# Moving the output-projection weight scaling and hi/lo split from the prelude into the first chunk of the first batch, across ScalarE, VectorE and TensorE

A Trainium2 kernel in raw Bass, reviewed for correctness before it was run.

## The reference

~~~python
import numpy as np
import jax
import jax.numpy as jnp
def _softmax(x, axis=-1):
    return jax.nn.softmax(x, axis=axis)
def _gelu(x):
    return jax.nn.gelu(x, approximate=True)
def _silu(x):
    return jax.nn.silu(x)
def _sigmoid(x):
    return jax.nn.sigmoid(x)
def _layernorm(x, axis=-1, eps=1e-05):
    m = jnp.mean(x, axis=axis, keepdims=True)
    v = jnp.var(x, axis=axis, keepdims=True)
    return (x - m) / jnp.sqrt(v + eps)
def _scatter_add(tgt, idx, src, axis=0):
    return tgt.at[idx].add(src)
def _segment_sum(src, seg, n):
    return jax.ops.segment_sum(src, seg, n)
kernel_name = 'mk_seq_preln_d1_jaxref_r2_d8caa2'
def setup_inputs(seed: int=0):
    np.random.seed(seed)
    _w = jnp.asarray
    def _L0_attn_setup():
        import jax, jax.numpy as jnp
        import numpy as np
        EMBED_DIM = 512
        NUM_HEADS = 16
        HEAD_DIM = EMBED_DIM // NUM_HEADS
        FEATURE_EPS = 1e-06
        DEN_EPS = 1e-06
        key = jax.random.key(seed)
        k_x, k_qw, k_qb, k_ow, k_ob = jax.random.split(key, 5)
        b, l = (2, 1024)
        x = jax.random.normal(k_x, (b, l, EMBED_DIM), dtype=jnp.float32)
        s = 1.0 / np.sqrt(EMBED_DIM)
        qkv_w = jax.random.uniform(k_qw, (3 * EMBED_DIM, EMBED_DIM), minval=-s, maxval=s, dtype=jnp.float32)
        qkv_b = jax.random.uniform(k_qb, (3 * EMBED_DIM,), minval=-s, maxval=s, dtype=jnp.float32)
        out_w = jax.random.uniform(k_ow, (EMBED_DIM, EMBED_DIM), minval=-s, maxval=s, dtype=jnp.float32)
        out_b = jax.random.uniform(k_ob, (EMBED_DIM,), minval=-s, maxval=s, dtype=jnp.float32)
        return {'x': x, 'qkv_w': qkv_w, 'qkv_b': qkv_b, 'out_w': out_w, 'out_b': out_b}
    _L0_attn_in = _L0_attn_setup()
    def _L0_ffn_setup():
        import jax, jax.numpy as jnp
        import numpy as np
        EPS = 1e-05
        key = jax.random.key(seed)
        kx, kw, kb = jax.random.split(key, 3)
        B, S, K, N = (8, 4096, 512, 512)
        x = jax.random.normal(kx, (B, S, K), dtype=jnp.float32)
        W = jax.random.normal(kw, (N, K), dtype=jnp.float32) * 0.02
        weight_scale = jnp.maximum(jnp.max(jnp.abs(W), axis=1, keepdims=True) / 127.0, EPS)
        weight_int8 = jnp.clip(jnp.round(W / weight_scale), -128, 127).astype(jnp.int8)
        bias = jax.random.normal(kb, (N,), dtype=jnp.float32) * 0.01
        return {'x': x, 'weight_int8': weight_int8, 'weight_scale': weight_scale, 'bias': bias}
    _L0_ffn_in = _L0_ffn_setup()
    _d = {'L0_attn_x': _L0_attn_in['x'], 'L0_attn_qkv_w': _L0_attn_in['qkv_w'], 'L0_attn_qkv_b': _L0_attn_in['qkv_b'], 'L0_attn_out_w': _L0_attn_in['out_w'], 'L0_attn_out_b': _L0_attn_in['out_b'], 'L0_ffn_weight_int8': _L0_ffn_in['weight_int8'], 'L0_ffn_weight_scale': _L0_ffn_in['weight_scale'], 'L0_ffn_bias': _L0_ffn_in['bias']}
    _x0 = _d['L0_attn_x']
    _d['L0_attn_x'] = jax.random.normal(jax.random.fold_in(jax.random.key(seed), 1), (8, 1024, 512), dtype=_x0.dtype)
    del _x0
    return _d
def reference(L0_attn_x, L0_attn_qkv_w, L0_attn_qkv_b, L0_attn_out_w, L0_attn_out_b, L0_ffn_weight_int8, L0_ffn_weight_scale, L0_ffn_bias):
    def _L0_attn_ref(x, qkv_w, qkv_b, out_w, out_b):
        import jax, jax.numpy as jnp
        import numpy as np
        EMBED_DIM = 512
        NUM_HEADS = 16
        HEAD_DIM = EMBED_DIM // NUM_HEADS
        FEATURE_EPS = 1e-06
        DEN_EPS = 1e-06
        b, l, e = x.shape
        qkv = (x @ qkv_w.T + qkv_b).reshape(b, l, 3, NUM_HEADS, HEAD_DIM)
        qkv = jnp.transpose(qkv, (2, 0, 3, 1, 4))
        q, k, v = (qkv[0], qkv[1], qkv[2])
        q = jax.nn.relu(q) + FEATURE_EPS
        k = jax.nn.relu(k) + FEATURE_EPS
        kv = jnp.cumsum(jnp.einsum('bhld,bhle->bhlde', k, v), axis=2)
        k_cum = jnp.cumsum(k, axis=2)
        num = jnp.einsum('bhld,bhlde->bhle', q, kv)
        den = jnp.maximum(jnp.einsum('bhld,bhld->bhl', q, k_cum)[..., None], DEN_EPS)
        out = num / den
        out = jnp.transpose(out, (0, 2, 1, 3)).reshape(b, l, e)
        return out @ out_w.T + out_b
    def _L0_ffn_ref(x, weight_int8, weight_scale, bias):
        import jax, jax.numpy as jnp
        import numpy as np
        EPS = 1e-05
        B, S, K = x.shape
        x2 = x.reshape(-1, K)
        x_scale = jnp.maximum(jnp.abs(x2).max() / 127.0, EPS)
        x_int8 = jnp.clip(jnp.round(x2 / x_scale), -128, 127).astype(jnp.int8)
        acc_i32 = jax.lax.dot_general(x_int8, weight_int8.T, dimension_numbers=(((1,), (0,)), ((), ())), preferred_element_type=jnp.int32)
        out = acc_i32.astype(jnp.float32) * x_scale * weight_scale.T
        out = out + bias
        return out.reshape(B, S, -1)
    x = L0_attn_x
    x = x + _L0_attn_ref(_layernorm(x, axis=-1), L0_attn_qkv_w, L0_attn_qkv_b, L0_attn_out_w, L0_attn_out_b)
    x = x + _L0_ffn_ref(_layernorm(x, axis=-1), L0_ffn_weight_int8, L0_ffn_weight_scale, L0_ffn_bias)
    return x
_drawn_inputs = setup_inputs
def setup_inputs(seed=0):
    import zlib
    import numpy as np
    out = dict(_drawn_inputs(seed))
    spreads = {}
    factors = {'L0_attn_qkv_b': 3.677, 'L0_ffn_bias': 6.282}
    for name, (base, spread) in spreads.items():
        noise = np.random.default_rng([zlib.crc32(name.encode()), seed]).standard_normal(out[name].shape)
        drawn = base * np.exp(spread * noise) if base else spread * noise
        out[name] = jnp.asarray(drawn.astype(out[name].dtype))
    for name, factor in factors.items():
        out[name] = (out[name] * factor).astype(out[name].dtype)
    return out
~~~

## The kernel before

This version passed the check below.

Parts that the change does not touch are left out, as marked.

~~~python
from contextlib import ExitStack
import numpy as np
import concourse.bass as bass
from concourse import mybir
ALU = mybir.AluOpType
ACT = mybir.ActivationFunctionType
AX = mybir.AxisListType
F32 = mybir.dt.float32
F32R = mybir.dt.float32r
BF16 = mybir.dt.bfloat16
F16 = mybir.dt.float16
I8 = mybir.dt.int8
I32 = mybir.dt.int32
P = 128
LN_EPS = 1e-05
FEATURE_EPS = 1e-06
DEN_EPS = 1e-06
SCALE_EPS = 1e-05
INT8_MAX = 127.0
SMALLEST = 1e-30
SCALE_FLOOR = 1e-20
EXPONENT_BITS = 0x7F800000
ROUND_MAGIC = 12582912.0
def build(nc, x, qkv_wt, qkv_b, qk_b, out_wt, out_b, ffn_wt, ffn_scale, ffn_bias, out):
    B, L, E = x.shape
    HEADS = 16
    D = E // HEADS
    EC = E // P
    CHUNK = P
    CB = L // CHUNK
    GROUP = 2
    GT = GROUP * CHUNK
    N = B * CB
    HG = HEADS // 4
    QK = 2 * HG
    VW = D + 1
    HB = HEADS // 2
    AHEAD = 2 * GROUP
    STACK_DMAS = 3 * 4
    LN_STEPS = 5
    WEIGHT_STEPS = 5
    FEATURE_STEPS = 10
    POWER_STEPS = 14
    OUT_STEPS = 6
    X_TOP = 2.0 ** 4
    W_TOP = 2.0 ** 10
    QK_TOP = X_TOP * W_TOP
    V_TOP = X_TOP * W_TOP
    OUT_TOP = 2.0 ** 10
    SCORE_TOP = 2.0 ** 13
    SCORE_FACTOR = SCORE_TOP / (D * QK_TOP ** 2)
    x_t = x.rearrange("b (c p) e -> (b c) p e", p=P)
    out_t = out.rearrange("b (c p) e -> (b c) p e", p=P)
    x1_spill = nc.dram_tensor("x1_spill", (N, P, E), F32, kind="Internal").ap()
    def tile_of(dram, n):
        return dram[n] if isinstance(n, int) else dram[bass.ds(n, 1)].rearrange("a p e -> (a p) e")
    with ExitStack() as top:
        def sem(name):
            return top.enter_context(nc.semaphore(name))
        def buf(stack, name, shape, dt=F32):
            return stack.enter_context(nc.sbuf_tensor(name, shape, dt))
# ... lines 62 to 68 left out
        RING = 2 * CB
# ... lines 70 to 143 left out
        with ExitStack() as one:
# ... lines 145 to 209 left out
            def bank(name, shape):
                return one.enter_context(nc.psum_tensor(name, shape, F32))
# ... lines 212 to 216 left out
            UNITS = [[("xt", 0)] + [("qk", i) for i in range(2, QK)],
# ... lines 218 to 230 left out
            def _(sp):
# ... lines 232 to 237 left out
                for c in range(GROUP, AHEAD):
                    load_x(c)
                sp.dma_start(wo_stage, out_wt.rearrange("(c p) n -> p c n", p=P)).then_inc(wo_loaded, 16)
                for c in range(AHEAD, CB):
                    load_x(c)
# ... lines 243 to 245 left out
                def stack_parts(b, g, kq):
                    units = slice(kq * HG, (kq + 1) * HG)
                    for s, part in (((0, qk_hi), (1, qk_hi), (2, qk_lo)), ((0, qk_hi), (2, qk_hi), (1, qk_lo)))[kq]:
                        sp.wait_ge(qk_hi_done if part is qk_hi else qk_lo_done,
                                   upto(b, GROUP * g, QK // GROUP, (kq + 1) * HG))
                        for r in range(4):
# ... lines 252 to 258 left out
                def body(b, first, last):
                    for c in range(CB):
                        if first and c == 1:
                            sp.wait_ge(wo_lo_done, 1)
                        if not (last and c // GROUP + 1 >= CB // GROUP):
                            stack_parts(b, c // GROUP + 1, c % GROUP)
# ... lines 265 to 269 left out
                def move_x(b, c, first, last):
# ... lines 271 to 275 left out
                    p = (c - 1) % CB
                    sp.wait_ge(x1_stored[p], (b if c == 0 else b + 1) * 16)
                    sp.wait_ge(x1_read, upto(b, c - 1))
                    sp.dma_start(xs[:, p, :], tile_of(x_t, b * CB + (c - 1 + CB))).then_inc(x_loaded[p], 16)
# ... lines 280 to 283 left out
            def _(pool):
# ... lines 285 to 305 left out
                def split_values(b, c):
                    at = (slice(None), (c // GROUP) % 2, c % GROUP)
                    pool.wait_ge(v_hi_done, upto(b, c))
                    pool.tensor_tensor(v_lo[at], v1[at], v_hi[at], ALU.subtract).then_inc(v_lo_done, 1)
                add_eps(0, 0)
                for c in range(GROUP, AHEAD):
# ... lines 312 to 314 left out
                def body(b, first, last):
                    for c in range(CB):
                        for r in range(4):
                            pool.wait_ge(sc_low, upto(b, c, 4, r + 1))
                            pool.nop(nofuse=True)
                            for am in (am_hi, am_lo):
                                ins = pool.affine_select(out=am[:, r, :, :], in_=am[:, r, :, :], compare_op=ALU.is_ge,
                                                         fill=0.0, base=0, pattern=[[0, HG], [1, CHUNK]],
                                                         channel_multiplier=-1)
                            ins.then_inc(masked, 1)
                        if not (last and c >= CB - AHEAD):
                            add_bias(b, c + AHEAD)
# ... lines 327 to 335 left out
            def _(pe):
                last_user = [None, None]
                def take_bank(b, kind, c, i):
                    n = unit_bank[(kind, c % GROUP if kind == "xt" else i)]
                    if last_user[n]:
# ... lines 341 to 343 left out
                        elif was == "qk":
                            pe.wait_ge(qk_done, upto(b, wc, QK // GROUP, wi + 1))
                        else:
                            pe.wait_ge(v_done, upto(b, wc))
                    last_user[n] = (kind, c, i)
# ... lines 349 to 373 left out
                def project(b, g, u):
                    (project_qk if u[0] == "qk" else project_v)(b, g, u[1])
                def place(c):
                    return (c // GROUP) % 2, slice(c % GROUP * P, (c % GROUP + 1) * P)
                def scores(b, c, r, first):
                    par, at = place(c)
                    if r == 0:
                        n = b * (CB // GROUP) + c // GROUP + 1
                        pe.wait_ge(stacked[0], n * STACK_DMAS * 16)
                        pe.wait_ge(stacked[1], n * STACK_DMAS * 16)
                    if not (first and c == 0 and r < 2):
                        pe.wait_ge(sc_low, upto(b, c, 4, r - 1))
                    for g in range(HG):
                        h = r * HG + g
                        mm = pe.matmul(sc[:, r % 2, g, :], stack[0:3 * D, par, 0, h, at], stack[0:3 * D, par, 1, h, at],
                                       start=True, stop=True)
                    mm.then_inc(sc_ready, 1)
                def transpose_attn(b, c):
                    pe.wait_ge(attn_ready, upto(b, c))
                    if c % CB < CB - 1:
                        pe.wait_ge(kn_copied, upto_inner(b, c))
                    for i in range(EC):
                        mm = pe.transpose(misc[:, i * P:(i + 1) * P],
                                          attn[:, 4 * i:4 * i + 4, :].rearrange("p h d -> p (h d)"), ident[:, :])
                    mm.then_inc(at_ready, 1)
                def project_out(b, c):
                    pe.wait_ge(at_lo_done, upto(b, c))
                    terms = [(k, wp, xp) for k in range(EC) for wp, xp in ((wo_hi, at_hi), (wo_lo, at_hi), (wo_hi, at_lo))]
                    for n, (k, wp, xp) in enumerate(terms):
                        mm = pe.matmul(misc[:, :], xp[:, k, :], wp[:, k, :], start=(n == 0), stop=(n == len(terms) - 1))
                    mm.then_inc(op_ready, 1)
                def transpose_keys(b, c, first):
                    par, at = place(c)
                    if not (first and c == 0):
                        pe.wait_ge(x1_ready, upto(b, c - 1))
                    for g in range(HG):
                        mm = pe.transpose(misc[:, g * P:(g + 1) * P], k_t[:, par, g, at], ident[:, :])
                    mm.then_inc(kn_ready, 1)
                def outputs(b, c, half, first):
                    par, at = place(c)
                    if not (first and c == 0):
                        pe.wait_ge(attn_ready, upto(b, c - 1))
                    if half == 0:
                        pe.wait_ge(v_lo_done, upto(b, c))
                        pe.wait_ge(masked, upto(b, c, 4))
                    clear = True
                    if c > 0:
                        pe.wait_ge(s_updated, upto_inner(b, c - 1, 2, half + 1))
                        for i in range(2):
                            g = 2 * half + i
                            pe.matmul(o[:, half, i * 4 * VW:(i + 1) * 4 * VW], q_t[:, par, g, at],
                                      state[:, g, :, :].rearrange("p h w -> p (h w)"),
                                      start=clear, stop=False, skip_group_check=True)
                            clear = False
                    for n in range(HB):
                        h = half * HB + n
                        for am, vp in ((am_hi, v_hi), (am_hi, v_lo), (am_lo, v_hi)):
                            mm = pe.matmul(o[:, half, n * VW:(n + 1) * VW], am[:, h % 4, h // 4, :],
                                           vp[:, par, c % GROUP, h, :], start=clear,
                                           stop=(n == HB - 1 and am is am_lo), skip_group_check=True)
                            clear = False
# ... lines 435 to 461 left out
                for i in range(QK):
                    if i % HG == 0:
                        pe.wait_ge(w_lo_done, 1 + i // HG)
                    if i == HG:
                        for c in range(GROUP, AHEAD):
                            transpose_x(0, c)
                        pe.wait_ge(sums_read, 3)
                    project_qk(0, 0, i, None if i < 2 else first_banks[i])
                pe.wait_ge(w_lo_done, 3)
                for j in range(GROUP):
# ... lines 472 to 479 left out
                def body(b, first, last):
# ... lines 481 to 483 left out
                    for c in range(CB):
# ... lines 485 to 500 left out
                        if first and c == 1:
                            pe.wait_ge(wo_lo_done, 1)
                        if not (first and c == 0):
                            project_out(b, c - 1)
# ... lines 505 to 520 left out
            def _(act):
# ... lines 522 to 527 left out
                def ln_root(b, g):
                    act.wait_ge(ln_var, b * (CB // GROUP) + g + 1)
                    act.activation(sq[:, :], ve[:, :], ACT.Sqrt).then_inc(ln_sqrt, 1)
                def split_x(b, c):
                    act.wait_ge(xt_ready, upto(b, c))
                    act.activation(xt_hi[:, (c // GROUP) % 2, :, c % GROUP * P:(c % GROUP + 1) * P],
                                   unit[:, unit_bank[("xt", c % GROUP)], :].rearrange("p (c n) -> p c n", c=EC),
                                   ACT.Copy).then_inc(xt_hi_done, 1)
                def features(b, g, i, src=None):
                    f = (i + HG) % QK
                    act.wait_ge(qk_ready, upto(b, GROUP * g, QK // GROUP, i + 1))
                    if src is None:
                        src = unit[:, unit_bank[("qk", i)], :]
                    act.activation((k_t if i < HG else q_t)[:, g % 2, i % HG, :], src[:, 0:GT], ACT.Relu,
                                   bias=qk_bias_scaled[:, f:f + 1]).then_inc(qk_done, 1)
                def split_qk(b, g, units):
                    for i in units:
                        if i < HG:
                            act.wait_ge(qk_done, upto(b, GROUP * g, QK // GROUP, i + 1))
                            act.activation(qk_hi[:, i, :], k_t[:, g % 2, i, :], ACT.Identity, bias=eps_scaled[:, 1:2]
                                           ).then_inc(qk_hi_done, 1)
                        else:
                            act.wait_ge(q_eps_done, upto(b, GROUP * g, HG // GROUP, i - HG + 1))
                            act.activation(qk_hi[:, i, :], q_t[:, g % 2, i - HG, :], ACT.Copy).then_inc(qk_hi_done, 1)
                def split_values(b, c):
                    act.wait_ge(v_done, upto(b, c))
                    act.activation(v_hi[:, (c // GROUP) % 2, c % GROUP, :, :], v1[:, (c // GROUP) % 2, c % GROUP, :, :],
                                   ACT.Copy).then_inc(v_hi_done, 1)
                def copy_scores(b, c, r, first):
                    if r == 0 and not (first and c == 0):
                        act.wait_ge(o_ready, upto(b, c - 1, 2))
                    act.wait_ge(sc_ready, upto(b, c, 4, r + 1))
                    act.activation(am_hi[:, r, :, :], sc[:, r % 2, :, :], ACT.Copy, scale=SCORE_FACTOR).then_inc(sc_copied, 1)
                def split_attn(b, c):
                    act.wait_ge(at_ready, upto(b, c))
                    act.activation(at_hi[:, :, :], misc[:, :].rearrange("p (c n) -> p c n", c=EC),
                                   ACT.Copy).then_inc(at_hi_done, 1)
                ln_root(0, 0)
                act.wait_ge(w_loaded[0], 16)
# ... lines 567 to 571 left out
                act.wait_ge(sums_read, 3)
                act.activation(bounds[:, 0:3], sums[:, 0:3], ACT.Sqrt, scale=2.0 * E * 1.01).then_inc(bounds_ready, 1)
                act.wait_ge(power_step, WEIGHT_STEPS)
                for n in (1, 0, 2):
                    act.activation(w_hi[:, :, n * E:(n + 1) * E], stage[:, :, n * E:(n + 1) * E], ACT.Copy,
                                   scale=w_scale[:, n:n + 1]).then_inc(w_hi_done, 1)
                act.wait_ge(power_step, FEATURE_STEPS)
                features(0, 0, 0)
                split_qk(0, 0, (0,))
                ln_root(0, 1)
                for i in range(1, HG):
                    features(0, 0, i, first_banks[i])
                    split_qk(0, 0, (i,))
                for c in range(GROUP, AHEAD):
                    split_x(0, c)
                features(0, 0, HG, first_banks[HG])
                for i in range(HG + 1, QK):
                    features(0, 0, i, first_banks[i])
                    split_qk(0, 0, (i - 1,))
                split_qk(0, 0, (QK - 1,))
                act.wait_ge(w_lo_done, 3)
                act.wait_ge(qk_hi_done, QK)
                for s in (0, 2):
                    for r in range(4):
                        act.dma_start(stack[s * D:(s + 1) * D, 0, 1, r * HG:(r + 1) * HG, :],
                                      qk_hi[r * D:(r + 1) * D, HG:QK, :]).then_inc(stacked[1], 16)
                act.wait_ge(wo_loaded, 16)
                act.activation(wo_squares, wo_stage, ACT.Square).then_inc(wo_squared, 1)
                for j in range(GROUP):
                    split_values(0, j)
                ln_root(0, 2)
                for i in range(2):
                    features(0, 1, i)
                act.wait_ge(wo_sums_read, 1)
                act.activation(wo_bound[:, :], sums[:, 3:4], ACT.Sqrt, scale=1.01).then_inc(wo_bound_ready, 1)
                act.wait_ge(out_step, OUT_STEPS)
                act.activation(wo_hi[:, :, :], wo_stage, ACT.Copy, scale=wo_scale[:, 0:1]).then_inc(wo_hi_done, 1)
                act.wait_ge(pool_consts, 5)
                act.activation(ident_bf[:, :], ident[:, :], ACT.Copy).then_inc(ffn_w_ready, 1)
                def body(b, first, last):
                    for c in range(CB):
                        if not (last and c >= CB - AHEAD):
                            split_x(b, c + AHEAD)
                        more = not (last and c // GROUP + 1 >= CB // GROUP)
                        todo = [(g, u[1]) for g, u in projections_of(c, last) if u[0] == "qk"]
                        def next_features(n):
                            for g, i in todo[:n]:
                                features(b, g, i)
                            del todo[:n]
                        copy_scores(b, c, 0, first)
                        copy_scores(b, c, 1, first)
                        if not (first and c == 0):
                            split_attn(b, c - 1)
                        if more:
                            split_qk(b, c // GROUP + 1, (6, 7) if c % GROUP == 1 else (0, 1))
                        if c % GROUP == 0:
                            next_features(2)
                        copy_scores(b, c, 2, first)
                        copy_scores(b, c, 3, first)
                        if more and c % GROUP == 0:
                            split_qk(b, c // GROUP + 1, (2, 3))
                        if c % GROUP == 0:
                            next_features(1)
                        if c % GROUP == 1 and not (last and c // GROUP + 3 >= CB // GROUP):
                            ln_root(b, c // GROUP + 3)
                        if more and c % GROUP == 1:
                            for j in range(GROUP):
                                split_values(b, c + 1 + j)
                        if c < CB - 1:
                            act.wait_ge(kn_ready, upto_inner(b, c))
                            act.activation(kn[:, :, :], misc[:, :].rearrange("p (g n) -> p g n", g=HG),
                                           ACT.Identity, bias=kn_eps[:, 0:1], scale=SCORE_FACTOR).then_inc(kn_copied, 1)
                        next_features(1)
                        next_features(len(todo))
                        if more and c % GROUP == 0:
                            split_qk(b, c // GROUP + 1, (4, 5))
                        if last and c == CB - 2:
                            act.dma_start(ffn_i8, ffn_wt.rearrange("(c p) n -> p c n", p=P)).then_inc(consts_loaded[6], 16)
                        if last and c == CB - 1:
                            act.wait_ge(consts_loaded[6], 16)
                            act.activation(ffn_w[:, :, :], ffn_i8.bitcast(I8), ACT.Copy).then_inc(ffn_w_ready, 1)
                batches(act, body)
                split_attn(B - 1, CB - 1)
            @block.vector
            def _(dve):
                def ln_moments(b, g, first):
                    for j in range(GROUP):
                        c = GROUP * g + j
                        dve.wait_ge(x_loaded[c % CB], (b + c // CB + 1) * 16)
                        dve.bn_stats(stats[:, j, :], xs[:, c % CB, :]).then_inc(ln_stats, 1)
                    for j in range(GROUP):
                        dve.wait_ge(ln_stats, upto(b, GROUP * g + j))
                        dve.nop(nofuse=True)
                        dve.bn_aggr(mv[:, j, :], stats[:, j, :]).then_inc(ln_mv, 1)
                    dve.wait_ge(ln_mv, upto(b, GROUP * g + 1))
                    dve.tensor_scalar(ve[:, :], mv[:, :, 1], LN_EPS, None, ALU.add).then_inc(ln_var, 1)
                def ln_normalise(b, g):
                    n = b * (CB // GROUP) + g
                    dve.wait_ge(ln_sqrt, n + 1)
                    dve.reciprocal(r0[:, :], sq[:, :]).then_inc(ln_step, 1)
                    dve.wait_ge(ln_step, n * LN_STEPS + 1)
                    dve.tensor_tensor(t0[:, :], r0[:, :], r0[:, :], ALU.mult).then_inc(ln_step, 1)
# ... lines 674 to 680 left out
                    for j in range(GROUP):
# ... lines 682 to 684 left out
                        dve.tensor_scalar(xn[:, j, :], xs[:, c % CB, :], mv[:, j, 0:1], rstd[:, j:j + 1],
                                          ALU.subtract, ALU.mult).then_inc(xn_ready, 1)
                def split_x(b, c):
                    par, at = (c // GROUP) % 2, slice(c % GROUP * P, (c % GROUP + 1) * P)
                    dve.wait_ge(xt_hi_done, upto(b, c))
                    dve.tensor_tensor(xt_lo[:, par, :, at], unit[:, unit_bank[("xt", c % GROUP)], :].rearrange("p (c n) -> p c n", c=EC),
                                      xt_hi[:, par, :, at], ALU.subtract).then_inc(xt_lo_done, 1)
                def finish_values(b, g, i):
                    dve.wait_ge(v_ready, upto(b, GROUP * g + i))
# ... lines 694 to 696 left out
                def split_qk(b, g, units):
                    for i in units:
                        dve.wait_ge(qk_hi_done, upto(b, GROUP * g, QK // GROUP, i + 1))
                        if i < HG:
                            dve.scalar_tensor_tensor(out=qk_lo[:, i, :], in0=k_t[:, g % 2, i, :], scalar=eps_scaled[:, 1:2],
                                                     in1=qk_hi[:, i, :], op0=ALU.add, op1=ALU.subtract).then_inc(qk_lo_done, 1)
                        else:
                            dve.tensor_tensor(qk_lo[:, i, :], q_t[:, g % 2, i - HG, :], qk_hi[:, i, :], ALU.subtract
                                              ).then_inc(qk_lo_done, 1)
                def split_scores(b, c, r):
                    dve.wait_ge(sc_copied, upto(b, c, 4, r + 1))
                    dve.scalar_tensor_tensor(out=am_lo[:, r, :, :], in0=sc[:, r % 2, :, :], scalar=SCORE_FACTOR,
                                             in1=am_hi[:, r, :, :], op0=ALU.mult, op1=ALU.subtract).then_inc(sc_low, 1)
                def split_attn(b, c):
                    dve.wait_ge(at_hi_done, upto(b, c))
                    dve.tensor_tensor(at_lo[:, :, :], misc[:, :].rearrange("p (c n) -> p c n", c=EC),
                                      at_hi[:, :, :], ALU.subtract).then_inc(at_lo_done, 1)
                def residual(b, c):
                    dve.wait_ge(op_ready, upto(b, c))
# ... lines 716 to 730 left out
                def den_max(b, c):
                    dve.wait_ge(o_ready, upto(b, c, 2))
                    dve.tensor_scalar(den[:, :, :], o[:, :, 0:HB * VW].rearrange("p a (h w) -> p a h w", w=VW)[:, :, :, D],
                                      den_eps[:, 0:1], None, ALU.max).then_inc(den_ready, 1)
                def den_reciprocal(b, c):
                    dve.wait_ge(den_ready, upto(b, c))
                    dve.reciprocal(rden[:, :, :], den[:, :, :]).then_inc(rden_ready, 1)
                def normalise(b, c, first):
                    if not (first and c == 0):
# ... lines 740 to 744 left out
                def add_to_state(b, c, half):
# ... lines 746 to 748 left out
                    for r in range(4):
                        own = state[D * r:D * (r + 1), 2 * half:2 * half + 2, r, :]
                        new = st[D * r:D * (r + 1), 0:8 * VW].rearrange("p (g h w) -> p g h w", g=2, h=4)[:, :, r, :]
                        if c == 0:
                            ins = dve.tensor_copy(own, new)
                        else:
                            ins = dve.tensor_tensor(own, new, own, ALU.add)
                    ins.then_inc(s_updated, 1)
                ln_moments(0, 0, True)
                ln_normalise(0, 0)
# ... lines 759 to 765 left out
                for n, src in enumerate(sum_banks):
                    dve.tensor_reduce(sums[:, n:n + 1], src, AX.X, ALU.max).then_inc(sums_read, 1)
                n = [0]
                def step(ins):
                    n[0] += 1
                    ins.then_inc(power_step, 1)
                    dve.wait_ge(power_step, n[0])
                dve.wait_ge(bounds_ready, 1)
                step(dve.tensor_scalar(largest[:, 0:2], bounds[:, 0:2], FEATURE_EPS, None, ALU.add))
                step(dve.tensor_scalar(largest[:, 2:3], bounds[:, 2:3], SMALLEST, None, ALU.max))
                step(dve.tensor_scalar(powers[:, :].bitcast(I32), largest[:, :].bitcast(I32), EXPONENT_BITS, None, ALU.bitwise_and))
                step(dve.reciprocal(inverse[:, :], powers[:, :]))
                step(dve.tensor_scalar(w_scale[:, :], inverse[:, :], W_TOP, None, ALU.mult))
                assert n[0] == WEIGHT_STEPS
                step(dve.tensor_scalar(qk_scale[:, :], inverse[:, 0:2], QK_TOP, None, ALU.mult))
                dve.wait_ge(consts_loaded[0], 16)
# ... lines 782 to 784 left out
                step(dve.tensor_scalar(kn_eps[:, :], eps_scaled[:, 1:2], SCORE_FACTOR, None, ALU.mult))
                assert n[0] == FEATURE_STEPS
                def split_weights(i, k):
                    dve.wait_ge(w_hi_done, i + 1)
                    dve.scalar_tensor_tensor(out=w_lo[:, :, k * E:(k + 1) * E], in0=stage[:, :, k * E:(k + 1) * E],
                                             scalar=w_scale[:, k:k + 1], in1=w_hi[:, :, k * E:(k + 1) * E],
                                             op0=ALU.mult, op1=ALU.subtract).then_inc(w_lo_done, 1)
                split_weights(0, 1)
                ln_moments(0, 1, True)
                split_weights(1, 0)
                ln_normalise(0, 1)
                split_qk(0, 0, (0,))
                split_weights(2, 2)
                split_qk(0, 0, (1,))
                step(dve.tensor_scalar(v_scale[:, :], inverse[:, 2:3], V_TOP, None, ALU.mult))
                step(dve.tensor_scalar(a_scale[:, :], inverse[:, 0:1], inverse[:, 1:2], SCORE_TOP / D, ALU.mult, ALU.mult))
                step(dve.tensor_scalar(den_eps[:, :], a_scale[:, :], DEN_EPS, None, ALU.mult))
                dve.wait_ge(consts_loaded[1], 16)
                step(dve.tensor_scalar(v_bias_scaled[:, :], v_bias[:, :], v_scale[:, 0:1], None, ALU.mult))
                assert n[0] == POWER_STEPS
                split_qk(0, 0, (2, 3))
                for c in range(GROUP, AHEAD):
                    split_x(0, c)
                split_qk(0, 0, (4, 5))
                dve.wait_ge(pool_consts, 5)
                finish_values(0, 0, 0)
                split_qk(0, 0, (6, 7))
                finish_values(0, 0, 1)
                ln_moments(0, 2, True)
                ln_normalise(0, 2)
                dve.wait_ge(wo_sums_ready, 1)
                dve.tensor_reduce(sums[:, 3:4], misc[:, :], AX.X, ALU.max).then_inc(wo_sums_read, 1)
                m = [0]
                def out_of(ins):
                    m[0] += 1
                    ins.then_inc(out_step, 1)
                    dve.wait_ge(out_step, m[0])
                dve.wait_ge(wo_bound_ready, 1)
                out_of(dve.tensor_scalar(wo_bound[:, :], wo_bound[:, :], SMALLEST, None, ALU.max))
                out_of(dve.tensor_scalar(wo_power[:, :].bitcast(I32), wo_bound[:, :].bitcast(I32), EXPONENT_BITS, None, ALU.bitwise_and))
                out_of(dve.reciprocal(wo_inverse[:, :], wo_power[:, :]))
                out_of(dve.tensor_scalar(wo_scale[:, :], wo_inverse[:, :], OUT_TOP, None, ALU.mult))
                out_of(dve.tensor_scalar(out_unscale[:, :], wo_power[:, :], 1.0 / OUT_TOP, None, ALU.mult))
                out_of(dve.tensor_scalar(out_unscale[:, :], powers[:, 2:3], out_unscale[:, 0:1], 1.0 / V_TOP, ALU.mult, ALU.mult))
                assert m[0] == OUT_STEPS
                dve.wait_ge(wo_hi_done, 1)
                dve.scalar_tensor_tensor(out=wo_lo[:, :, :], in0=wo_stage, scalar=wo_scale[:, 0:1], in1=wo_hi[:, :, :],
                                         op0=ALU.mult, op1=ALU.subtract).then_inc(wo_lo_done, 1)
                def body(b, first, last):
                    for c in range(CB):
                        g = c // GROUP + 1
                        more = not (last and g >= CB // GROUP)
                        next_ln = c % GROUP == 1 and not (last and g + 2 >= CB // GROUP)
                        if not (last and c >= CB - AHEAD):
                            split_x(b, c + AHEAD)
                        split_scores(b, c, 0)
                        split_scores(b, c, 1)
                        if not (first and c == 0):
                            split_attn(b, c - 1)
                        if more:
                            split_qk(b, g, (6, 7) if c % GROUP == 1 else (0, 1))
                        if more and c % GROUP == 1:
                            finish_values(b, g, 0)
                        split_scores(b, c, 2)
                        split_scores(b, c, 3)
                        if next_ln:
                            ln_moments(b, g + 2, first)
                        if more and c % GROUP == 1:
                            finish_values(b, g, 1)
                        if not (first and c == 0):
                            residual(b, c - 1)
                        if more and c % GROUP == 0:
                            split_qk(b, g, (2, 3))
                        if next_ln:
                            ln_normalise(b, g + 2)
                        if c % GROUP == 0 and not (first and c == 0):
                            x1_moments(b, c - 1)
                            if c == 0:
                                keep_stats(b - 1)
                        den_max(b, c)
                        den_reciprocal(b, c)
                        normalise(b, c, first)
                        if c < CB - 1:
                            add_to_state(b, c, 0)
                        if c % GROUP == 1 and not (last and c == CB - 1):
                            x1_moments(b, c - 1)
                        if c < CB - 1:
                            add_to_state(b, c, 1)
                        if more and c % GROUP == 0:
                            split_qk(b, g, (4, 5))
                batches(dve, body)
                split_attn(B - 1, CB - 1)
                x1_moments(B - 1, CB - 2)
                residual(B - 1, CB - 1)
                x1_moments(B - 1, CB - 1)
                keep_stats(B - 1)
        with ExitStack() as two:
            ROUNDS = N // RING
            DEEP = 4
            BIAS_STEPS = 6
            def seen(i, t):
# ... lines 886 to 918 left out
            tp = [two.enter_context(nc.psum_tensor(f"tp{i}", [P, 2 * EC, P], BF16)) for i in range(DEEP)]
            acc = [two.enter_context(nc.psum_tensor(f"acc{i}", [P, E], F32)) for i in range(DEEP)]
# ... lines 921 to 968 left out
            def _(pool):
# ... lines 970 to 975 left out
                pool.wait_ge(row_max_ready, 1)
                pool.partition_all_reduce(all_max[:, :], row_max[:, :], P, bass.bass_isa.ReduceOp.max).then_inc(all_max_ready, 1)
                def add_residual(i, t, first, last):
                    wait_x1(pool, i, t, last)
# ... lines 980 to 988 left out
            def _(pe):
# ... lines 990 to 1007 left out
                LAG = 2
# ... lines 1009 to 1017 left out
            def _(act):
                act.dma_start(fb_row[:, :], ffn_bias.partition_broadcast(P)).then_inc(consts_loaded[5], 16)
                act.dma_start(dq_row[:, :], ffn_scale.rearrange("n a -> (n a)").partition_broadcast(P)).then_inc(consts_loaded[4], 16)
                act.wait_ge(step2, 1)
                act.activation(sq_all[:, :], ve_all[:, :], ACT.Sqrt).then_inc(root_ready, 1)
                act.wait_ge(affine_ready, 2)
                def fetch(i, first):
                    if not first:
                        act.wait_ge(u_ready, seen(i, -1))
                    src = affine[:, i] if isinstance(i, int) else affine[:, bass.ds(i, 1)].rearrange("p a s c -> p (a s) c")
                    act.activation(cur[:, :, :], src, ACT.Copy).then_inc(cur_ready, 1)
                    act.wait_ge(cur_ready, i + 1)
                def scale_tile(i, t, first, last):
# ... lines 1031 to 1033 left out
                    act.activation(u[:, t % DEEP, :], tile_x1(t, last), ACT.Identity, bias=cur[:, 1, t:t + 1],
                                   scale=cur[:, 0, t:t + 1]).then_inc(u_ready, 1)
                def turn_out(i, t, first):
                    act.wait_ge(tp_ready, seen(i, t))
                    if not (first and t < DEEP):
                        act.wait_ge(acc_ready, seen(i, t - DEEP))
                    act.activation(xq_t[:, t % DEEP, :, :], tp[t % DEEP][:, 0:EC, :], ACT.Copy).then_inc(xq_t_ready, 1)
                OUT_LAG = 2
                def body(i, first, last):
# ... lines 1043 to 1051 left out
            def _(dve):
# ... lines 1053 to 1055 left out
                def after():
                    dve.wait_ge(step2, n[0])
                def step(ins):
                    n[0] += 1
                    ins.then_inc(step2, 1)
                dve.wait_ge(batch_stats, B)
                step(dve.tensor_scalar(ve_all[:, :], col(1), LN_EPS, None, ALU.add))
# ... lines 1063 to 1078 left out
                after()
                dve.tensor_reduce(row_max[:, :], absmax[:, :], AX.X, ALU.max).then_inc(row_max_ready, 1)
                dve.wait_ge(consts_loaded[4], 16)
                step(dve.tensor_scalar(is_zero[:, :], dq_row[:, :], 0.0, SCALE_FLOOR, ALU.is_equal, ALU.mult))
# ... lines 1083 to 1101 left out
                m = [0]
                def bias_of(ins):
                    m[0] += 1
                    ins.then_inc(bias_step, 1)
                    dve.wait_ge(bias_step, m[0])
                bias_of(dve.tensor_scalar(fb_left[:, :], fb_over_w[:, :], inv_scale[:, 0:1], None, ALU.mult))
# ... lines 1108 to 1125 left out
                BACK = 3
# ... lines 1127 to 1134 left out
def kernel(L0_attn_x, L0_attn_qkv_w, L0_attn_qkv_b, L0_attn_out_w, L0_attn_out_b, L0_ffn_weight_int8,
# ... lines 1136 to 1139 left out
    E = L0_attn_x.shape[-1]
# ... lines 1141 to 1152 left out
    ins = [nc.dram_tensor(name, a.shape, mybir.dt.from_np(a.dtype), kind="ExternalInput").ap() for name, a in arrays.items()]
    out = nc.dram_tensor("out", arrays["x"].shape, F32, kind="ExternalOutput").ap()
# ... lines 1155 to 1158 left out
~~~

## The change

The power-of-two scale for the output-projection weights, and their split into `wo_hi` and `wo_lo`, is not needed until the first `project_out` in chunk 1. The change takes this ScalarE/VectorE exchange out of the prelude, so the first chunk's scores can start sooner, and runs it once under `first and c == 0`. On ScalarE it follows the key copy, and on VectorE it becomes `scale_out()` after the second pair of query/key splits. TensorE now waits on `wo_sums_read` before the first key transposes reuse `misc`.

~~~diff
--- before.py
+++ after.py
@@ -403,9 +403,11 @@
                         mm = pe.matmul(misc[:, :], xp[:, k, :], wp[:, k, :], start=(n == 0), stop=(n == len(terms) - 1))
                     mm.then_inc(op_ready, 1)
                 def transpose_keys(b, c, first):
                     par, at = place(c)
-                    if not (first and c == 0):
+                    if first and c == 0:
+                        pe.wait_ge(wo_sums_read, 1)
+                    else:
                         pe.wait_ge(x1_ready, upto(b, c - 1))
                     for g in range(HG):
                         mm = pe.transpose(misc[:, g * P:(g + 1) * P], k_t[:, par, g, at], ident[:, :])
                     mm.then_inc(kn_ready, 1)
@@ -601,12 +603,8 @@
                     split_values(0, j)
                 ln_root(0, 2)
                 for i in range(2):
                     features(0, 1, i)
-                act.wait_ge(wo_sums_read, 1)
-                act.activation(wo_bound[:, :], sums[:, 3:4], ACT.Sqrt, scale=1.01).then_inc(wo_bound_ready, 1)
-                act.wait_ge(out_step, OUT_STEPS)
-                act.activation(wo_hi[:, :, :], wo_stage, ACT.Copy, scale=wo_scale[:, 0:1]).then_inc(wo_hi_done, 1)
                 act.wait_ge(pool_consts, 5)
                 act.activation(ident_bf[:, :], ident[:, :], ACT.Copy).then_inc(ffn_w_ready, 1)
                 def body(b, first, last):
                     for c in range(CB):
@@ -640,8 +638,13 @@
                         if c < CB - 1:
                             act.wait_ge(kn_ready, upto_inner(b, c))
                             act.activation(kn[:, :, :], misc[:, :].rearrange("p (g n) -> p g n", g=HG),
                                            ACT.Identity, bias=kn_eps[:, 0:1], scale=SCORE_FACTOR).then_inc(kn_copied, 1)
+                        if first and c == 0:
+                            act.wait_ge(wo_sums_read, 1)
+                            act.activation(wo_bound[:, :], sums[:, 3:4], ACT.Sqrt, scale=1.01).then_inc(wo_bound_ready, 1)
+                            act.wait_ge(out_step, OUT_STEPS)
+                            act.activation(wo_hi[:, :, :], wo_stage, ACT.Copy, scale=wo_scale[:, 0:1]).then_inc(wo_hi_done, 1)
                         next_features(1)
                         next_features(len(todo))
                         if more and c % GROUP == 0:
                             split_qk(b, c // GROUP + 1, (4, 5))
@@ -813,24 +816,25 @@
                 ln_moments(0, 2, True)
                 ln_normalise(0, 2)
                 dve.wait_ge(wo_sums_ready, 1)
                 dve.tensor_reduce(sums[:, 3:4], misc[:, :], AX.X, ALU.max).then_inc(wo_sums_read, 1)
-                m = [0]
-                def out_of(ins):
-                    m[0] += 1
-                    ins.then_inc(out_step, 1)
-                    dve.wait_ge(out_step, m[0])
-                dve.wait_ge(wo_bound_ready, 1)
-                out_of(dve.tensor_scalar(wo_bound[:, :], wo_bound[:, :], SMALLEST, None, ALU.max))
-                out_of(dve.tensor_scalar(wo_power[:, :].bitcast(I32), wo_bound[:, :].bitcast(I32), EXPONENT_BITS, None, ALU.bitwise_and))
-                out_of(dve.reciprocal(wo_inverse[:, :], wo_power[:, :]))
-                out_of(dve.tensor_scalar(wo_scale[:, :], wo_inverse[:, :], OUT_TOP, None, ALU.mult))
-                out_of(dve.tensor_scalar(out_unscale[:, :], wo_power[:, :], 1.0 / OUT_TOP, None, ALU.mult))
-                out_of(dve.tensor_scalar(out_unscale[:, :], powers[:, 2:3], out_unscale[:, 0:1], 1.0 / V_TOP, ALU.mult, ALU.mult))
-                assert m[0] == OUT_STEPS
-                dve.wait_ge(wo_hi_done, 1)
-                dve.scalar_tensor_tensor(out=wo_lo[:, :, :], in0=wo_stage, scalar=wo_scale[:, 0:1], in1=wo_hi[:, :, :],
-                                         op0=ALU.mult, op1=ALU.subtract).then_inc(wo_lo_done, 1)
+                def scale_out():
+                    m = [0]
+                    def out_of(ins):
+                        m[0] += 1
+                        ins.then_inc(out_step, 1)
+                        dve.wait_ge(out_step, m[0])
+                    dve.wait_ge(wo_bound_ready, 1)
+                    out_of(dve.tensor_scalar(wo_bound[:, :], wo_bound[:, :], SMALLEST, None, ALU.max))
+                    out_of(dve.tensor_scalar(wo_power[:, :].bitcast(I32), wo_bound[:, :].bitcast(I32), EXPONENT_BITS, None, ALU.bitwise_and))
+                    out_of(dve.reciprocal(wo_inverse[:, :], wo_power[:, :]))
+                    out_of(dve.tensor_scalar(wo_scale[:, :], wo_inverse[:, :], OUT_TOP, None, ALU.mult))
+                    out_of(dve.tensor_scalar(out_unscale[:, :], wo_power[:, :], 1.0 / OUT_TOP, None, ALU.mult))
+                    out_of(dve.tensor_scalar(out_unscale[:, :], powers[:, 2:3], out_unscale[:, 0:1], 1.0 / V_TOP, ALU.mult, ALU.mult))
+                    assert m[0] == OUT_STEPS
+                    dve.wait_ge(wo_hi_done, 1)
+                    dve.scalar_tensor_tensor(out=wo_lo[:, :, :], in0=wo_stage, scalar=wo_scale[:, 0:1], in1=wo_hi[:, :, :],
+                                             op0=ALU.mult, op1=ALU.subtract).then_inc(wo_lo_done, 1)
                 def body(b, first, last):
                     for c in range(CB):
                         g = c // GROUP + 1
                         more = not (last and g >= CB // GROUP)
@@ -854,8 +858,10 @@
                         if not (first and c == 0):
                             residual(b, c - 1)
                         if more and c % GROUP == 0:
                             split_qk(b, g, (2, 3))
+                        if first and c == 0:
+                            scale_out()
                         if next_ln:
                             ln_normalise(b, g + 2)
                         if c % GROUP == 0 and not (first and c == 0):
                             x1_moments(b, c - 1)
~~~

## The check

The check is the build for the chip, then a run in the instruction-level simulator with its race detector on. The run must end, and the outputs must be finite and agree with the reference within bounds. The ways it can end:

A. it passes
B. a data race: two accesses to the same memory (SBUF, PSUM or DRAM) that nothing orders, a PSUM bank conflict among them
C. a semaphore race: a wait that different increments can meet, or an increment or clear that is not ordered with a wait and can change what the wait sees
D. deadlock or hang: instructions wait on each other for ever, whether the build finds the cycle, the simulator stops, or the run times out
E. NaN or inf turns up in an output or on the way
F. wrong values: finite, but they differ from the reference by more than the check allows
G. a read of memory that was never written or still holds another tile's data, or an access out of bounds
H. the build refuses the kernel: no space, an operand or instruction that the hardware rules do not allow, or a check of the builder such as low-precision accumulation
I. the chip stops the program with an error

## The review, before the run

**Deadlock (new cross waits in chunk 0).**
- ScalarE reaches the new block after `act.wait_ge(kn_ready, ...)`. It signals `wo_bound_ready`, then waits for `out_step` = 6.
- Before `scale_out()`, VectorE does `split_x(0,4)`, `split_scores` 0 to 3, and `split_qk` (0,1) and (2,3). These need `xt_hi_done`, `sc_copied` 1 to 4, and `qk_hi_done` up to 8+4 = 12. ScalarE issues all of them before its kn copy, so VectorE arrives.
- `kn_ready` needs TensorE to reach `transpose_keys`. For c = 0 its new wait is `wo_sums_read`, which VectorE raises in its prelude.
- Other shown TensorE waits at c = 0 are `stacked`, `sc_low`, `masked`, `v_lo_done` and the bank waits. None needs VectorE work placed after `scale_out()`.
- ScalarE's features for units 5 to 7 already came after the kn copy, so no bank wait ahead of the key transposes can depend on them.
- Inside the exchange, VectorE makes six `out_step` increments, ScalarE waits for 6, then `wo_hi_done`, then `wo_lo_done`. The chain has no cycle.

**`misc` bank.**
- The weight-sum matmul writes it, VectorE's `tensor_reduce` reads it, and the key transposes overwrite it. `pe.wait_ge(wo_sums_read, 1)` now orders the last two directly.
- ScalarE reads it after `kn_ready`. `transpose_attn` waits on `kn_copied`.
- By the Trainium skill's "PSUM — Partial Sum Buffer", engines must be separated per bank and quadrant. These waits do that.

**`wo_stage` (least trust).**
- Its declaration is not shown, and it now stays live through most of chunk 0.
- It holds 4·512·4 = 8192 bytes per partition. That equals one `stack[:, par, kq]` slot if `stack` is 16-bit: 16·256·2 = 8192.
- SyncE waits `wo_lo_done` at `first and c == 1`, just before `stack_parts(0, 1, 1)`. That points to parity 1, kq 1, whose overwrite stays guarded.
- At c = 0 SyncE writes only kq 0. If `wo_stage` were there instead, the change would race, but the guard would then sit one chunk too late.

**`wo_squares`.**
- Its home is hidden too, and ScalarE no longer waits on `wo_sums_read` before chunk 0.
- If it is the kq 0 slot, SyncE's overwrite waits `qk_hi_done` ≥ 12. Unit 3's split follows `copy_scores(0,0,3)`, hence `sc_ready` 4.
- TensorE score r = 2 waits on `sc_low`, which VectorE raises after its prelude reduce. The read of the squares is therefore finished.
- The Trainium skill's "TensorE: Matmul & The Clock Gate" also says matmuls complete in program order.

**Orderings lost from the prelude.**
- `qk_hi` units 0 and 1 are rewritten after `copy_scores` 0 and 1. Those scores waited for both `stacked` semaphores, so the group-0 stacking DMAs have finished reading.
- `split_x(0,4)` follows `xt_ready`, which follows the group-0 projections.
- VectorE's body operations before `scale_out()` each wait on a ScalarE increment made in that chunk, so they also follow ScalarE's prelude.
- `sq`: `ln_root(0,3)` waits on `ln_var`, raised after `ln_normalise(0,2)` in VectorE order.

**Consumers.**
- TensorE takes `wo_hi`/`wo_lo` after `wo_lo_done` at c = 1, before `project_out(0,0)`. `wo_lo_done` follows `wo_hi_done`.
- `out_unscale` is finished before the first `residual`, which runs at c = 1 on the same engine, and each step waits on `out_step`.

**Counts and trips.** `first and c == 0` selects one trip in the first batch. Each `wo_*` semaphore rises once; `out_step` rises six times from one engine. For c = 0 of later batches `transpose_keys` keeps its `x1_ready` wait.

**Shapes, dtypes, numerics.** The instructions are the same with the same operands. `sums[:, 3:4]` and `powers[:, 2:3]` are not rewritten in the shown code between the old and new positions.

Chances: A 88%, B 5%, C 1%, D 3%, E 0.5%, F 1%, G 0.5%, H 0.5%, I 0.5%.

Forecast: A.

## The result

The version passed the check. It also gave the right result on a Trainium2 chip.

## An earlier try

An earlier version of this change failed with a data race:

~~~text
PsumBankConflict: PSUM bank conflict (core 0): DVE READ(misc) and the earlier PE WRITE(misc) both use PSUM bank 7, partitions 0-31, and nothing orders them: the earlier instruction is PE instruction #239 and engine DVE is only synchronized with PE instructions through #223. Two engines may not access one 2048-byte PSUM bank within the same 32-partition quadrant at the same time, reads included and whether or not their bytes overlap (here partitions 0-127 on PE and 0-127 on DVE): the bank is one single-ported RAM per partition and the hardware does not arbitrate. On trn2 the NEFF runs to completion and NRT reports TRAINIUM_NC_ERROR_TYPE_PSUM_COLLISION (NRT_EXEC_COMPLETED_WITH_ERR, code 1004), a colliding read can return corrupted data and a colliding Activation or DVE write is mostly dropped; measured for every pairing of a PE write, an Activation read or write and a DVE read or write in one block, clean across quadrants and across banks. Order the two with a semaphore wait, or put them on different banks. (neuron-cc's scheduler fences such pairs, in a pass concourse does not run; Tile serializes the accesses to each PSUM bank.)
[cut]
~~~

From that version to this one:

~~~diff
--- before.py
+++ after.py
@@ -398,19 +398,21 @@
                     mm.then_inc(at_ready, 1)
                 def project_out(b, c):
                     pe.wait_ge(at_lo_done, upto(b, c))
                     terms = [(k, wp, xp) for k in range(EC) for wp, xp in ((wo_hi, at_hi), (wo_lo, at_hi), (wo_hi, at_lo))]
                     for n, (k, wp, xp) in enumerate(terms):
                         mm = pe.matmul(misc[:, :], xp[:, k, :], wp[:, k, :], start=(n == 0), stop=(n == len(terms) - 1))
                     mm.then_inc(op_ready, 1)
                 def transpose_keys(b, c, first):
                     par, at = place(c)
-                    if not (first and c == 0):
+                    if first and c == 0:
+                        pe.wait_ge(wo_sums_read, 1)
+                    else:
                         pe.wait_ge(x1_ready, upto(b, c - 1))
                     for g in range(HG):
                         mm = pe.transpose(misc[:, g * P:(g + 1) * P], k_t[:, par, g, at], ident[:, :])
                     mm.then_inc(kn_ready, 1)
                 def outputs(b, c, half, first):
                     par, at = place(c)
                     if not (first and c == 0):
                         pe.wait_ge(attn_ready, upto(b, c - 1))
                     if half == 0:
@@ -807,21 +809,21 @@
                 for c in range(GROUP, AHEAD):
                     split_x(0, c)
                 split_qk(0, 0, (4, 5))
                 dve.wait_ge(pool_consts, 5)
                 finish_values(0, 0, 0)
                 split_qk(0, 0, (6, 7))
                 finish_values(0, 0, 1)
                 ln_moments(0, 2, True)
                 ln_normalise(0, 2)
+                dve.wait_ge(wo_sums_ready, 1)
+                dve.tensor_reduce(sums[:, 3:4], misc[:, :], AX.X, ALU.max).then_inc(wo_sums_read, 1)
                 def scale_out():
-                    dve.wait_ge(wo_sums_ready, 1)
-                    dve.tensor_reduce(sums[:, 3:4], misc[:, :], AX.X, ALU.max).then_inc(wo_sums_read, 1)
                     m = [0]
                     def out_of(ins):
                         m[0] += 1
                         ins.then_inc(out_step, 1)
                         dve.wait_ge(out_step, m[0])
                     dve.wait_ge(wo_bound_ready, 1)
                     out_of(dve.tensor_scalar(wo_bound[:, :], wo_bound[:, :], SMALLEST, None, ALU.max))
                     out_of(dve.tensor_scalar(wo_power[:, :].bitcast(I32), wo_bound[:, :].bitcast(I32), EXPONENT_BITS, None, ALU.bitwise_and))
                     out_of(dve.reciprocal(wo_inverse[:, :], wo_power[:, :]))
~~~

## Which parts matter

Each of these was run through the same check:

- the change without its part at lines 605 to 608 (from `act.wait_ge(wo_sums_read, 1)`) of the kernel before: deadlocked ("DeadlockException: Deadlock detected! / simulate(): machine quiescent with 64 timeline(s) still parked — deadlock: /   core 0 I-1676: parked on DeviceAcquire { device: Engine { engine: PE, component: WAIT_STAGE }, role: OTHER, parts: DeviceParts { mask: 65535, mode: 0 } }")
- the change without its part at lines 644 to 644 (from `next_features(1)`) of the kernel before: deadlocked ("DeadlockException: Deadlock detected! / simulate(): machine quiescent with 20 timeline(s) still parked — deadlock: /   core 0 I-102: parked on SemWait { wait: SyncWait { sync_type: semaphore, id: 132, ant_name: Some("wo_lo_done"), wait_mode: sem_ge_imm, wait_value: Some(1), wait_reg: None }, receive_overhead_ns: 0 }")

## Why

The version passed the simulator check and gave the right result on the chip. Three places carry the risk.

**`misc`, between the weight-sum read and the first key transposes.** VectorE's prelude waits `dve.wait_ge(wo_sums_ready, 1)`, reduces `misc` and raises `wo_sums_read`. TensorE's `transpose_keys` waits `pe.wait_ge(wo_sums_read, 1)` when `first and c == 0`, then writes `misc`. ScalarE reads it after `kn_ready`.

The earlier try shows the slip. It kept the reduce inside `scale_out()`, which VectorE's body reaches only after the score splits, and `transpose_keys` had no wait in the first chunk. The tool reported a `DVE READ(misc)` against an earlier `PE WRITE(misc)`, with VectorE synchronised only through an earlier TensorE instruction.

The weight sums themselves were covered by `wo_sums_ready`. Later `misc` writers such as `transpose_attn(0, 0)` wait on `attn_ready`, which VectorE appears to raise in `normalise` (those lines are left out), after `scale_out()`. Among the code shown, that leaves the key transposes as the writer. Beyond the bank conflict, the reduce could have read transposed keys instead of weight sums; that value error is reasoned, not run.

The repair made two edits together: the reduce went back to the prelude and the wait was added. Neither was run alone. With the reduce in the prelude, `sc_low` already follows it in VectorE order, and `scores` for r = 2 waits on `sc_low`. Whether that alone protects the transposes depends on TensorE's order in lines left out.

**The exchange between ScalarE and VectorE.** In ScalarE's body order it comes after the four `copy_scores` and the key copy. In VectorE's body order `scale_out()` comes after the four `split_scores` and the `split_qk` calls for units 0 to 3. Everything VectorE needs from ScalarE before `scale_out()` is issued before ScalarE's `act.wait_ge(out_step, OUT_STEPS)`. Six increments meet that wait, then `wo_hi_done` and `wo_lo_done` follow.

Two runs show that the halves must move together.
- With the old ScalarE block left in the prelude, the run deadlocked. By the code, ScalarE waits there on `out_step` before its body. The six steps lie in VectorE's body, behind `split_x`, which needs `xt_hi_done` from ScalarE's body. The printed message names only a parked TensorE stage, so this placement is reasoned from the code.
- Without the block added to ScalarE's body, nothing raises `wo_bound_ready`. VectorE stops in `scale_out()` and never raises `wo_lo_done`. The message names a wait for `wo_lo_done` ≥ 1, which SyncE and TensorE both hold at `first and c == 1`.

**`wo_stage` and the weights' consumers.** `wo_stage` is now read until `wo_lo` is made in chunk 0. SyncE's `sp.wait_ge(wo_lo_done, 1)` comes before its chunk-1 stacking. TensorE's wait of the same kind comes before `project_out(b, c - 1)`, and `out_unscale` is complete before the first `residual` in VectorE order. If the stacking of chunk 0 wrote over `wo_stage`, the longer lifetime would race; the race detector reported nothing.

**Not settled.** The declarations of `wo_stage` and `wo_squares` are left out, so what they share memory with is inferred. No timing is shown. The repaired wait with the reduce still inside `scale_out()` was not run; it could hang if TensorE's transposes precede the last scores.

## On a chip

The Trainium skill's "PSUM — Partial Sum Buffer" says two engines collide when they are on one bank and quadrant at the same time, and that the hardware neither stalls nor arbitrates, so what a missing wait between two engines does on a chip depends on timing. Here the chip run gave the right result, and the `misc` accesses are ordered by semaphores in the code rather than by timing. Repeated runs and any gain in speed are not shown.

## The review in hindsight

The forecast was right. The step that decided it was placing the exchange in both engines' body order: VectorE's work before `scale_out()` needs only what ScalarE "issues all of" before its key copy. The first deadlocked run confirms that the position of ScalarE's half matters; the second shows that VectorE's half cannot finish without it.

The `misc` paragraph was also the right one to write: "`pe.wait_ge(wo_sums_read, 1)` now orders the last two directly." The earlier try, without that wait and with the reduce placed later, raced on that buffer.

The review used the prelude reduce and `sc_low` to close `wo_squares`, but did not mention that the same pair may also order `misc`. That is an omission, not an error. The `wo_stage` reasoning stayed conditional because the declaration is left out, and the review marked it as the place of least trust. No real flaw.

## What to carry to other kernels

When a step shared by two engines moves from a prelude into a loop, move both halves and check that whatever one engine needs from the other before its own half is issued ahead of the other's waits in its half. A half left behind, or not added, deadlocked here. When a read of a PSUM bank moves later, list the bank's next writers and find the wait that holds each one back; an ordering that came from the old position may be gone, and the earlier try raced in this way.
